# Software-pipelined routing: expert routing moved one block step later, interleaved with the GRU chain on VectorE, with logits moved from T2 to T1

A Trainium2 kernel in raw Bass, reviewed for correctness before it was run.

## The reference

~~~python
import numpy as np
import jax
import jax.numpy as jnp
def _softmax(x, axis=-1):
    return jax.nn.softmax(x, axis=axis)
def _gelu(x):
    return jax.nn.gelu(x, approximate=True)
def _silu(x):
    return jax.nn.silu(x)
def _sigmoid(x):
    return jax.nn.sigmoid(x)
def _layernorm(x, axis=-1, eps=1e-05):
    m = jnp.mean(x, axis=axis, keepdims=True)
    v = jnp.var(x, axis=axis, keepdims=True)
    return (x - m) / jnp.sqrt(v + eps)
def _scatter_add(tgt, idx, src, axis=0):
    return tgt.at[idx].add(src)
def _segment_sum(src, seg, n):
    return jax.ops.segment_sum(src, seg, n)
kernel_name = 'mk_seq_preln_d1_jaxref_r8_c0f5d7'
def setup_inputs(seed: int=0):
    np.random.seed(seed)
    _w = jnp.asarray
    def _L0_attn_setup():
        import jax, jax.numpy as jnp
        import numpy as np
        EPS = 1e-08
        def log_g(x):
            return jnp.where(x >= 0, jnp.log(jax.nn.relu(x) + 0.5 + EPS), -jax.nn.softplus(-x) + EPS)
        key = jax.random.key(seed)
        k_x, k_w = jax.random.split(key)
        B, S, D, H = (8, 512, 128, 128)
        x_t = jax.random.normal(k_x, (B, S, D), dtype=jnp.float32)
        std = np.sqrt(2.0 / (5.0 * (3 * H)))
        W = jax.random.normal(k_w, (3 * H, D), dtype=jnp.float32) * std
        return {'x_t': x_t, 'W': W}
    _L0_attn_in = _L0_attn_setup()
    def _L0_ffn_setup():
        import jax, jax.numpy as jnp
        import numpy as np
        B, S, D, E, F = (2, 256, 128, 8, 512)
        key = jax.random.key(seed)
        k1, k2, k3, k4 = jax.random.split(key, 4)
        x = jax.random.normal(k1, (B, S, D), dtype=jnp.float32)
        gate_w = jax.random.normal(k2, (E, D), dtype=jnp.float32) * 0.02
        w1 = jax.random.normal(k3, (E, D, F), dtype=jnp.float32) * 0.02
        w2 = jax.random.normal(k4, (E, F, D), dtype=jnp.float32) * 0.02
        return {'x': x, 'gate_w': gate_w, 'w1': w1, 'w2': w2}
    _L0_ffn_in = _L0_ffn_setup()
    _d = {'L0_attn_x_t': _L0_attn_in['x_t'], 'L0_attn_W': _L0_attn_in['W'], 'L0_ffn_gate_w': _L0_ffn_in['gate_w'], 'L0_ffn_w1': _L0_ffn_in['w1'], 'L0_ffn_w2': _L0_ffn_in['w2']}
    _x0 = _d['L0_attn_x_t']
    _d['L0_attn_x_t'] = jax.random.normal(jax.random.fold_in(jax.random.key(seed), 1), (16, 256, 128), dtype=_x0.dtype)
    del _x0
    return _d
def reference(L0_attn_x_t, L0_attn_W, L0_ffn_gate_w, L0_ffn_w1, L0_ffn_w2):
    def _L0_attn_ref(x_t, W):
        import jax, jax.numpy as jnp
        import numpy as np
        EPS = 1e-08
        def log_g(x):
            return jnp.where(x >= 0, jnp.log(jax.nn.relu(x) + 0.5 + EPS), -jax.nn.softplus(-x) + EPS)
        H = W.shape[0] // 3
        gates = jnp.einsum('bsd,hd->bsh', x_t, W)
        f_gate = gates[..., :H]
        i_gate = gates[..., H:2 * H]
        hidden = gates[..., 2 * H:]
        diff = jax.nn.softplus(-f_gate) - jax.nn.softplus(-i_gate)
        log_f = -jax.nn.softplus(diff)
        log_i = -jax.nn.softplus(-diff)
        log_tilde_h = log_g(hidden)
        log_values = log_i + log_tilde_h
        log_coeffs = log_f
        a_star = jnp.cumsum(log_coeffs + EPS, axis=1)
        log_h0_plus_b_star = jax.lax.cumlogsumexp(log_values - a_star, axis=1)
        h_t = jnp.exp(a_star + log_h0_plus_b_star)
        return h_t
    def _L0_ffn_ref(x, gate_w, w1, w2):
        import jax, jax.numpy as jnp
        import numpy as np
        B, S, D, E, F = (2, 256, 128, 8, 512)
        b, s, d = x.shape
        n_experts = w1.shape[0]
        tokens = x.reshape(-1, d)
        logits = tokens @ gate_w.T
        expert_ids = jnp.argmax(logits, axis=-1)
        dispatch = jax.nn.one_hot(expert_ids, n_experts, dtype=tokens.dtype)
        h = jnp.einsum('td,edf->etf', tokens, w1)
        h = jax.nn.gelu(h, approximate=False)
        out_e = jnp.einsum('etf,efd->etd', h, w2)
        out = jnp.einsum('etd,te->td', out_e, dispatch)
        return out.reshape(b, s, d)
    x = L0_attn_x_t
    x = x + _L0_attn_ref(_layernorm(x, axis=-1), L0_attn_W)
    x = x + _L0_ffn_ref(_layernorm(x, axis=-1), L0_ffn_gate_w, L0_ffn_w1, L0_ffn_w2)
    return x
_drawn_inputs = setup_inputs
def setup_inputs(seed=0):
    import zlib
    import numpy as np
    out = dict(_drawn_inputs(seed))
    spreads = {}
    factors = {}
    for name, (base, spread) in spreads.items():
        noise = np.random.default_rng([zlib.crc32(name.encode()), seed]).standard_normal(out[name].shape)
        drawn = base * np.exp(spread * noise) if base else spread * noise
        out[name] = jnp.asarray(drawn.astype(out[name].dtype))
    for name, factor in factors.items():
        out[name] = (out[name] * factor).astype(out[name].dtype)
    return out
~~~

## The kernel before

This version passed the check below.

~~~python
import concourse.bass as bass
from concourse import mybir
from contextlib import ExitStack
def build_gru_and_routed_ffn(nc, x_in, W_in, gate_w_in, w1_in, w2_in, out):
    f32, bf16, i32 = mybir.dt.float32, mybir.dt.bfloat16, mybir.dt.int32
    ALU, ACT, AX = mybir.AluOpType, mybir.ActivationFunctionType, mybir.AxisListType
    P = 128
    B, S, D = x_in.shape
    H = W_in.shape[0] // 3
    E, _, F = w1_in.shape
    T = B * S
    NT = T // P
    BT = 4
    N = BT * P
    NB = NT // BT
    FC = F // P
    NS = NT + E - 1
    GROUP = 3
    NG = NS // GROUP
    RING = 6
    REGION = T + P
    NO_TOKEN = 2 * T
    LN_EPS, EPS = 1e-5, 1e-8
    x_tiles = x_in.rearrange("b s d -> (b s) d").rearrange("(n p) d -> p n d", p=P)
    out_rows = out.rearrange("b s d -> (b s) d")
    rows = nc.dram_tensor("rows_by_expert", (E * REGION, D + 1), f32, kind="Internal").ap()
    ctx = ExitStack()
    with ctx:
        def sb(name, shape, dt=f32):
            return ctx.enter_context(nc.sbuf_tensor(name, shape, dt))
        def sem(name):
            return ctx.enter_context(nc.semaphore(name))
        ident = sb("ident", [P, P])
        ones = sb("ones", [P, P], bf16)
        before = sb("before", [P, P], bf16)
        neg_half = sb("neg_half", [P, BT])
        ln_eps = sb("ln_eps", [P, BT])
        eps = sb("eps", [P, 1])
        scan_ones = sb("scan_ones", [P, E])
        prefer_first = sb("prefer_first", [P, E])
        region_at = sb("region_at", [P, E])
        slot_no = sb("slot_no", [1, NS])
        filler = sb("filler", [P, D + 1])
        W_nat = sb("W_nat", [P, 3, D])
        WT = sb("WT", [P, 3, H])
        gw_nat = sb("gw_nat", [E, D])
        gw_sum = sb("gw_sum", [E, 1])
        gw_mean = sb("gw_mean", [E, 1])
        gw_cen = sb("gw_cen", [E, D])
        gwT = sb("gwT", [P, E])
        w1 = sb("w1", [P, E * F])
        w1h = sb("w1h", [P, E * F], bf16)
        w1l = sb("w1l", [P, E * F], bf16)
        w2 = sb("w2", [P, E * FC * D])
        x = sb("x", [P, NT, D])
        row = sb("row", [P, NT, D + 1])
        st = sb("st", [P, 2, BT, 6])
        mv = sb("mv", [P, 2, BT, 2])
        ve = sb("ve", [P, 2, BT])
        rstd = sb("rstd", [P, NB, BT])
        xn = sb("xn", [P, 2, BT, D])
        xnT = sb("xnT", [P, 4, N])
        L = sb("L", [P, 2, 3, N])
        G = sb("G", [P, 2, N])
        ls = sb("ls", [P, 2, 3, N])
        nd = sb("nd", [P, 2, N])
        sp = sb("sp", [P, 2, N])
        FS = sb("FS", [P, 2, 2, N])
        val = sb("val", [P, 2, N])
        h = sb("h", [P, 2, N])
        lg_h = sb("lg_h", [P, BT, E])
        lg = sb("lg", [P, BT, E])
        best = sb("best", [P, BT])
        tied = sb("tied", [P, BT, E])
        pref = sb("pref", [P, BT, E])
        bestp = sb("bestp", [P, BT])
        O = sb("O", [P, 2, BT, E], bf16)
        Osum = sb("Osum", [P, E])
        run = sb("run", [P, NB + 1, E], bf16)
        placed = sb("placed", [P, BT, E])
        sel = sb("sel", [P, BT, E])
        place = sb("place", [P, 2, BT], i32)
        n_f = sb("n_f", [1, E])
        n_up = sb("n_up", [1, E], i32)
        nt_i = sb("nt_i", [1, E], i32)
        nt = sb("nt", [1, E])
        cs = sb("cs", [1, E])
        fill_f = sb("fill_f", [1, E])
        fill_at = sb("fill_at", [1, E], i32)
        past = sb("past", [1, NS, E])
        past_nt = sb("past_nt", [1, NS, E])
        e_of = sb("e_of", [1, NS])
        base = sb("base", [1, NS])
        in_e = sb("in_e", [1, NS])
        e_row = sb("e_row", [1, NS])
        at_f = sb("at_f", [1, NS])
        slot_at = sb("slot_at", [1, NS], i32)
        slot_w = sb("slot_w", [1, NS], i32)
        xg = [sb(f"xg{n}", [P, D + 1]) for n in range(NS)]
        st2 = sb("st2", [P, NS, 6])
        mv2 = sb("mv2", [P, NS, 2])
        ve2 = sb("ve2", [P, NS])
        rstd2 = sb("rstd2", [P, NS])
        xn2 = sb("xn2", [P, 3, D])
        xh = sb("xh", [P, 3, P], bf16)
        xl = sb("xl", [P, 3, P], bf16)
        hid = sb("hid", [P, 3, F])
        yo = [sb(f"yo{k}", [P, D]) for k in range(RING)]
        T1 = ctx.enter_context(nc.psum_tensor("T1", [P, 512], f32))
        T2 = ctx.enter_context(nc.psum_tensor("T2", [P, 512], f32))
        gates = [ctx.enter_context(nc.psum_tensor(f"gates{k}", [P, 3, N], f32)) for k in range(2)]
        PU = [gates[0][:, k, :] for k in range(3)]
        PY = [gates[1][:, k, 0:D] for k in range(3)]
        PX = [T1[:, 0:P], T2[:, 0:P]]
        names = """ident_zero ident_done before_one before_done pool_consts dve_consts W_loaded gw_loaded w1_loaded
        w2_loaded gw_steps gw_centred WT_ready WT_sb stats ve_done rstd_done norm xT_ready xT_sb gates_done absd expd
        lnd ls_done nd_done ad_done spe_done sp_done logF_done F_done g_done v_done scan_done hb_ready x2_done
        lg_ready route pref_done onehot run_done rank_ready place_done w1h_done w1l_done
        n_ready table fillers_ready slots_ready fillers_stored stats2 aggr2 ve2_done rstd2_done norm2 xg_turned
        xh_done xl_done up_done gelu_done down_done y_done""".split()
        s = {n: sem(n) for n in names}
        x_loaded = [sem(f"x_loaded{b}") for b in range(NB)]
        rows_scattered = [sem(f"rows_scattered{q}") for q in range(2)]
        rows_loaded = [sem(f"rows_loaded{g}") for g in range(NG)]
        scattered = [sem(f"scattered{k}") for k in range(RING)]
        def wait(eng, name, value):
            if type(value) is not int or value > 0:
                eng.wait_ge(s[name] if type(name) is str else name, value)
        def is_block(b):
            return 0 <= b < NB
        STEPS = range(-3, NB + 2)
        FFN_STEPS = range(-6, NS + 4)
        def is_slot(n):
            return 0 <= n < NS
        block = ctx.enter_context(nc.Block())
        @block.sync
        def _(sp):
            sp.dma_start(x[:, 0:BT, :], x_tiles[:, 0:BT, :]).then_inc(x_loaded[0], 16)
            sp.dma_start(W_nat[:], W_in.rearrange("(g p) d -> p g d", p=P)).then_inc(s["W_loaded"], 16)
            sp.dma_start(gw_nat[:], gate_w_in).then_inc(s["gw_loaded"], 16)
            for b in range(1, NB):
                sp.dma_start(x[:, b * BT:(b + 1) * BT, :], x_tiles[:, b * BT:(b + 1) * BT, :]).then_inc(x_loaded[b], 16)
            sp.dma_start(w1[:].rearrange("p (e f) -> p e f", e=E), w1_in.rearrange("e d f -> d e f")).then_inc(s["w1_loaded"], 16)
            sp.dma_start(w2[:].rearrange("p (e c d) -> p e c d", e=E, c=FC),
                         w2_in.rearrange("e (c p) d -> p e c d", p=P)).then_inc(s["w2_loaded"], 16)
            sp.wait_ge(s["fillers_ready"], 1)
            for e in range(E):
                at = sp.value_load(fill_at[0:1, e:e + 1], min_val=e * REGION, max_val=e * REGION + T)
                sp.dma_start(rows[bass.ds(at, P), :], filler[:]).then_inc(s["fillers_stored"], 16)
            sp.wait_ge(s["slots_ready"], 1)
            sp.wait_ge(s["fillers_stored"], 16 * E)
            for q in range(2):
                sp.wait_ge(rows_scattered[q], 16 * NT // 2)
            for n in range(NS):
                at = sp.value_load(slot_at[0:1, n:n + 1], min_val=0, max_val=E * REGION - P)
                sp.dma_start(xg[n][:], rows[bass.ds(at, P), :]).then_inc(rows_loaded[n // GROUP], 16)
        @block.gpsimd
        def _(pool):
            pool.memset(ident[:], 0.0).then_inc(s["ident_zero"], 1)
            pool.memset(before[:], 1.0).then_inc(s["before_one"], 1)
            pool.memset(neg_half[:], -0.5)
            pool.memset(ln_eps[:], LN_EPS)
            pool.memset(filler[:], 0.0)
            pool.wait_ge(s["ident_zero"], 1)
            pool.affine_select(out=ident[:], in_=ident[:], compare_op=ALU.not_equal, fill=1.0, base=0,
                               pattern=[[-1, P]], channel_multiplier=1).then_inc(s["ident_done"], 1)
            pool.iota(prefer_first[:], [[-1, E]], base=E, channel_multiplier=0, allow_small_or_imprecise_dtypes=True)
            pool.iota(region_at[:], [[REGION, E]], base=0, channel_multiplier=0, allow_small_or_imprecise_dtypes=True)
            pool.iota(slot_no[:], [[1, NS]], base=0, channel_multiplier=0, allow_small_or_imprecise_dtypes=True)
            pool.iota(row[:, :, D:D + 1].rearrange("p t a -> p (t a)").bitcast(i32), [[P, NT]], base=0, channel_multiplier=1)
            pool.wait_ge(s["before_one"], 1)
            pool.affine_select(out=before[:], in_=before[:], compare_op=ALU.is_gt, fill=0.0, base=0,
                               pattern=[[1, P]], channel_multiplier=-1).then_inc(s["pool_consts"], 1)
            pool.wait_ge(s["pool_consts"], 1)
            pool.iota(filler[:, D:D + 1].bitcast(i32), [[0, 1]], base=NO_TOKEN, channel_multiplier=0).then_inc(s["pool_consts"], 1)
            last_row = pool.to_reg(E * REGION - 1)
            last_token = pool.to_reg(T - 1)
            def scatter_rows(b, t0, t1):
                for t in range(t0, t1):
                    pool.indirect_dma_start(rows, bass.IndirectOffsetOnAxis(place[:, b % 2, t:t + 1], 0), row[:, b * BT + t, :],
                                            None, bounds_check=last_row, oob_is_err=False).then_inc(rows_scattered[b % 2], 16)
            for i in STEPS:
                if is_block(b := i - 1):
                    wait(pool, "F_done", b + 1)
                    pool.tensor_tensor(G[:, b % 2], G[:, b % 2], FS[:, b % 2, 1], ALU.add).then_inc(s["g_done"], 1)
                if is_block(b := i):
                    wait(pool, "ls_done", b + 1)
                    wait(pool, "logF_done", b - 1)
                    pool.tensor_tensor(nd[:, b % 2], ls[:, b % 2, 0], ls[:, b % 2, 1], ALU.subtract).then_inc(s["nd_done"], 1)
                if is_block(b := i - 2):
                    wait(pool, "place_done", b + 1)
                    scatter_rows(b, 0, 2)
                if is_block(b := i + 3):
                    q = b % 2
                    wait(pool, "stats", 2 * b + 2)
                    pool.tensor_tensor(ve[:, q], mv[:, q, :, 1], ln_eps[:], ALU.add).then_inc(s["ve_done"], 1)
                    wait(pool, "ve_done", b + 1)
                    pool.tensor_tensor(rstd[:, b], ve[:, q], neg_half[:], ALU.pow).then_inc(s["rstd_done"], 1)
                if is_block(b := i - 2):
                    scatter_rows(b, 2, BT)
            for n in FFN_STEPS:
                if is_slot(n - 4):
                    r = (n - 4) % RING
                    pool.wait_ge(s["y_done"], n - 3)
                    pool.indirect_dma_start(out_rows, bass.IndirectOffsetOnAxis(xg[n - 4][:, D:D + 1].bitcast(i32), 0), yo[r][:],
                                            None, bounds_check=last_token, oob_is_err=False).then_inc(scattered[r], 16)
                if (n + 6) % GROUP == 0 and is_slot(n + 6):
                    g = (n + 6) // GROUP
                    c = slice(g * GROUP, (g + 1) * GROUP)
                    wait(pool, "aggr2", g + 1)
                    pool.tensor_tensor(ve2[:, c], mv2[:, c, 1], ln_eps[:, 0:GROUP], ALU.add).then_inc(s["ve2_done"], 1)
                    wait(pool, "ve2_done", g + 1)
                    pool.tensor_tensor(rstd2[:, c], ve2[:, c], neg_half[:, 0:GROUP], ALU.pow).then_inc(s["rstd2_done"], 1)
            for r in range(RING):
                pool.wait_ge(scattered[r], 16 * ((NS - 1 - r) // RING + 1))
        @block.scalar
        def _(act):
            act.preload_act_table_set("natural_log_exp_and_others")
            act.wait_ge(s["WT_ready"], 1)
            act.activation(WT[:].rearrange("p g h -> p (g h)"), T1[:, 0:3 * H], ACT.Copy)
            act.activation(gwT[:], T1[:, 3 * H:3 * H + E], ACT.Copy).then_inc(s["WT_sb"], 1)
            act.wait_ge(s["dve_consts"], 1)
            for i in STEPS:
                if is_block(b := i + 2):
                    wait(act, "xT_ready", b + 1)
                    wait(act, "lg_ready", b - 3)
                    act.activation(xnT[:, b % 4], T2[:], ACT.Copy).then_inc(s["xT_sb"], 1)
                if is_block(b := i + 1):
                    q = b % 2
                    wait(act, "gates_done", b + 1)
                    wait(act, "ls_done", b - 1)
                    act.activation(L[:, q, 2], gates[q][:, 2, :], ACT.Relu, scale=-1.0)
                    act.activation(L[:, q, 0:2], gates[q][:, 0:2, :], ACT.Abs).then_inc(s["absd"], 1)
                    wait(act, "v_done", b - 1)
                    act.activation(G[:, q], gates[q][:, 2, :], ACT.Relu)
                    wait(act, "absd", b + 1)
                    act.activation(L[:, q], L[:, q], ACT.Exp, scale=-1.0).then_inc(s["expd"], 1)
                if is_block(b := i):
                    q = b % 2
                    wait(act, "ad_done", b + 1)
                    act.activation(sp[:, q], sp[:, q], ACT.Exp, scale=-1.0).then_inc(s["spe_done"], 1)
                    wait(act, "spe_done", b + 1)
                    act.activation(sp[:, q], sp[:, q], ACT.Ln, bias=1.0).then_inc(s["sp_done"], 1)
                if is_block(b := i + 1):
                    q = b % 2
                    wait(act, "expd", b + 1)
                    act.activation(L[:, q], L[:, q], ACT.Ln, bias=1.0).then_inc(s["lnd"], 1)
                if is_block(b := i):
                    q = b % 2
                    wait(act, "logF_done", b + 1)
                    wait(act, "scan_done", b - 1)
                    act.activation(FS[:, q], ls[:, q, 1:3], ACT.Exp, bias=eps[:, 0:1]).then_inc(s["F_done"], 1)
                if i == NB - 1:
                    act.wait_ge(s["w1_loaded"], 16)
                if i >= NB - 1:
                    for c in ([0], [1, 2], [3])[i - NB + 1]:
                        c4 = slice(c * E * F // 4, (c + 1) * E * F // 4)
                        act.activation(w1h[:, c4], w1[:, c4], ACT.Copy).then_inc(s["w1h_done"], 1)
            act.preload_act_table_set("gelu_and_others")
            for n in FFN_STEPS:
                if is_slot(n):
                    wait(act, "up_done", n + 1)
                    wait(act, "down_done", n - 2)
                    act.activation(hid[:, n % 3], PU[n % 3], ACT.Gelu).then_inc(s["gelu_done"], 1)
                if is_slot(m := n + 2):
                    wait(act, "xg_turned", m + 1)
                    wait(act, "up_done", m - 2)
                    act.activation(xh[:, m % 3], PX[m % 2], ACT.Copy).then_inc(s["xh_done"], 1)
        @block.vector
        def _(dve):
            dve.memset(ones[:], 1.0)
            dve.memset(eps[:], EPS)
            dve.memset(scan_ones[:], 1.0)
            dve.memset(run[:, 0], 0.0).then_inc(s["dve_consts"], 1)
            dve.wait_ge(s["gw_loaded"], 16)
            dve.tensor_reduce(gw_sum[:], gw_nat[:], AX.X, ALU.add).then_inc(s["gw_steps"], 1)
            dve.wait_ge(s["gw_steps"], 1)
            dve.tensor_scalar(gw_mean[:], gw_sum[:], 1.0 / D, None, ALU.mult).then_inc(s["gw_steps"], 1)
            dve.wait_ge(s["gw_steps"], 2)
            dve.tensor_scalar(gw_cen[:], gw_nat[:], gw_mean[:, 0:1], None, ALU.subtract).then_inc(s["gw_centred"], 1)
            routed = [0]
            def after(ins):
                routed[0] += 1
                ins.then_inc(s["route"], 1)
                dve.wait_ge(s["route"], routed[0])
            def tiles_of(ap):
                return ap.unsqueeze(1).to_broadcast([P, BT, E])
            def experts_of(ap):
                return ap.unsqueeze(2).to_broadcast([P, BT, E])
            for i in STEPS:
                if is_block(b := i):
                    q = b % 2
                    wait(dve, "lnd", b + 1)
                    dve.scalar_tensor_tensor(ls[:, q].rearrange("p g n -> p (g n)"),
                                             gates[q][:].rearrange("p g n -> p (g n)"), 0.0,
                                             L[:, q].rearrange("p g n -> p (g n)"), ALU.min, ALU.subtract).then_inc(s["ls_done"], 1)
                if is_block(b := i - 1):
                    q = b % 2
                    wait(dve, "g_done", b + 1)
                    dve.scalar_tensor_tensor(val[:, q], FS[:, q, 0], 1.0, G[:, q], ALU.subtract, ALU.mult).then_inc(s["v_done"], 1)
                    wait(dve, "v_done", b + 1)
                    for n in range(N // S):
                        c = slice(n * S, (n + 1) * S)
                        ins = dve.tensor_tensor_scan(h[:, q, c], FS[:, q, 0, c], val[:, q, c], 0.0, ALU.mult, ALU.subtract)
                    ins.then_inc(s["scan_done"], 1)
                if is_block(b := i + 3):
                    wait(dve, x_loaded[b], 16)
                    for t in range(BT):
                        ins = dve.bn_stats(st[:, b % 2, t], x[:, b * BT + t])
                    ins.then_inc(s["stats"], 1)
                if is_block(b := i):
                    wait(dve, "nd_done", b + 1)
                    dve.tensor_scalar(sp[:, b % 2].bitcast(i32), nd[:, b % 2].bitcast(i32), 0x7FFFFFFF, None, ALU.bitwise_and).then_inc(s["ad_done"], 1)
                if is_block(b := i + 3):
                    wait(dve, "stats", 2 * b + 1)
                    for t in range(BT):
                        ins = dve.bn_aggr(mv[:, b % 2, t], st[:, b % 2, t])
                    ins.then_inc(s["stats"], 1)
                if is_block(b := i - 1):
                    c = slice(b * BT, (b + 1) * BT)
                    wait(dve, "hb_ready", b + 1)
                    dve.tensor_tensor(row[:, c, 0:D], x[:, c, :], T1[:].rearrange("p (t d) -> p t d", t=BT), ALU.add).then_inc(s["x2_done"], 1)
                    wait(dve, "lg_ready", b + 1)
                    after(dve.tensor_tensor(lg_h[:], T2[:, BT * E:2 * BT * E].rearrange("p (t e) -> p t e", t=BT),
                                            experts_of(rstd[:, b]), ALU.mult))
                    after(dve.tensor_tensor(lg[:], T2[:, 0:BT * E].rearrange("p (t e) -> p t e", t=BT), lg_h[:], ALU.add))
                    after(dve.tensor_reduce(best[:], lg[:], AX.X, ALU.max))
                    after(dve.tensor_tensor(tied[:], lg[:], experts_of(best[:]), ALU.is_equal))
                    dve.tensor_tensor(pref[:], tied[:], tiles_of(prefer_first[:]), ALU.mult).then_inc(s["pref_done"], 1)
                if is_block(b := i):
                    q = b % 2
                    wait(dve, "sp_done", b + 1)
                    dve.scalar_tensor_tensor(ls[:, q, 1], nd[:, q], 0.0, sp[:, q], ALU.min, ALU.subtract).then_inc(s["logF_done"], 1)
                if is_block(b := i - 1):
                    wait(dve, "pref_done", b + 1)
                    after(dve.tensor_reduce(bestp[:], pref[:], AX.X, ALU.max))
                    dve.tensor_tensor(O[:, b % 2], pref[:], experts_of(bestp[:]), ALU.is_equal).then_inc(s["onehot"], 1)
                if is_block(b := i + 3):
                    wait(dve, "rstd_done", b + 1)
                    wait(dve, "xT_ready", b - 1)
                    for t in range(BT):
                        ins = dve.tensor_scalar(xn[:, b % 2, t], x[:, b * BT + t], mv[:, b % 2, t, 0:1], rstd[:, b, t:t + 1],
                                                ALU.subtract, ALU.mult)
                    ins.then_inc(s["norm"], 1)
                if is_block(b := i - 1):
                    q = b % 2
                    wait(dve, "onehot", b + 1)
                    after(dve.tensor_reduce(Osum[:], O[:, q].rearrange("p t e -> p e t"), AX.X, ALU.add))
                    dve.tensor_tensor(run[:, b + 1], run[:, b], Osum[:], ALU.add).then_inc(s["run_done"], 1)
                    wait(dve, "rank_ready", b + 1)
                    after(dve.tensor_tensor(placed[:], T1[:, 0:BT * E].rearrange("p (t e) -> p t e", t=BT),
                                            tiles_of(region_at[:]), ALU.add))
                    after(dve.tensor_tensor(sel[:], placed[:], O[:, q], ALU.mult))
                    wait(dve, rows_scattered[q], 16 * BT * (b // 2))
                    with nc.allow_low_precision("whole numbers below 2**24"):
                        dve.tensor_reduce(place[:, q], sel[:], AX.X, ALU.add).then_inc(s["place_done"], 1)
            def per_slot(ap):
                return ap.unsqueeze(1).to_broadcast([1, NS, E])
            dve.wait_ge(s["n_ready"], 1)
            after(dve.tensor_copy(n_f[:], T2[0:1, 0:E]))
            dve.tensor_scalar(n_up[:], n_f[:], float(P - 1), None, ALU.add)
            after(dve.tensor_tensor(fill_f[:], n_f[:], region_at[0:1, :], ALU.add))
            dve.tensor_copy(fill_at[:], fill_f[:]).then_inc(s["fillers_ready"], 1)
            after(dve.tensor_scalar(nt_i[:], n_up[:], 7, None, ALU.arith_shift_right))
            after(dve.tensor_copy(nt[:], nt_i[:]))
            after(dve.tensor_tensor_scan(cs[:], scan_ones[0:1, :], nt[:], 0.0, ALU.mult, ALU.add))
            after(dve.tensor_tensor(past[:], per_slot(cs[:]), slot_no[:].unsqueeze(2).to_broadcast([1, NS, E]), ALU.is_le))
            dve.tensor_reduce(e_of[:], past[:], AX.X, ALU.add)
            after(dve.tensor_tensor(past_nt[:], past[:], per_slot(nt[:]), ALU.mult))
            dve.tensor_scalar(e_row[:], e_of[:], float(REGION), None, ALU.mult)
            after(dve.tensor_reduce(base[:], past_nt[:], AX.X, ALU.add))
            dve.tensor_scalar(slot_w[:], e_of[:], float(E - 1), float(F), ALU.min, ALU.mult)
            after(dve.tensor_tensor(in_e[:], slot_no[:], base[:], ALU.subtract))
            after(dve.scalar_tensor_tensor(at_f[:], in_e[:], float(P), e_row[:], ALU.mult, ALU.add))
            dve.tensor_scalar(slot_at[:], at_f[:], fill_f[0:1, E - 1:E], None, ALU.min).then_inc(s["slots_ready"], 1)
            for c in range(4):
                c4 = slice(c * E * F // 4, (c + 1) * E * F // 4)
                dve.wait_ge(s["w1h_done"], c + 1)
                dve.tensor_tensor(w1l[:, c4], w1[:, c4], w1h[:, c4], ALU.subtract).then_inc(s["w1l_done"], 1)
            for n in FFN_STEPS:
                if is_slot(m := n - 3):
                    wait(dve, "down_done", m + 1)
                    if m >= RING:
                        dve.wait_ge(scattered[m % RING], 16 * (m // RING))
                    dve.tensor_tensor(yo[m % RING][:], PY[m % 3], xg[m][:, 0:D], ALU.add).then_inc(s["y_done"], 1)
                if is_slot(m := n + 3):
                    wait(dve, "rstd2_done", m // GROUP + 1)
                    wait(dve, "xg_turned", m - 2)
                    dve.tensor_scalar(xn2[:, m % 3], xg[m][:, 0:D], mv2[:, m, 0:1], rstd2[:, m:m + 1], ALU.subtract, ALU.mult).then_inc(s["norm2"], 1)
                group = (n + 6) % GROUP == 0 and is_slot(n + 6)
                if group:
                    g = (n + 6) // GROUP
                    dve.wait_ge(rows_loaded[g], 16 * GROUP)
                    for m in range(n + 6, n + 6 + GROUP):
                        ins = dve.bn_stats(st2[:, m], xg[m][:, 0:D])
                    ins.then_inc(s["stats2"], 1)
                if is_slot(m := n + 2):
                    wait(dve, "xh_done", m + 1)
                    wait(dve, "up_done", m - 2)
                    dve.tensor_tensor(xl[:, m % 3], PX[m % 2], xh[:, m % 3], ALU.subtract).then_inc(s["xl_done"], 1)
                if group:
                    dve.wait_ge(s["stats2"], g + 1)
                    for m in range(n + 6, n + 6 + GROUP):
                        ins = dve.bn_aggr(mv2[:, m], st2[:, m])
                    ins.then_inc(s["aggr2"], 1)
        @block.tensor
        def _(pe):
            pe.wait_ge(s["ident_done"], 1)
            pe.wait_ge(s["W_loaded"], 16)
            for g in range(3):
                pe.transpose(T1[:, g * H:(g + 1) * H], W_nat[:, g, :], ident[:])
            pe.wait_ge(s["gw_centred"], 1)
            pe.transpose(T1[:, 3 * H:3 * H + E], gw_cen[:], ident[0:E, 0:E]).then_inc(s["WT_ready"], 1)
            for i in STEPS:
                if is_block(b := i - 1):
                    wait(pe, "xT_sb", min(b + 4, NB))
                    for t in range(BT):
                        pe.matmul(T2[:, t * E:(t + 1) * E], xnT[:, b % 4, t * P:(t + 1) * P], gwT[:], start=True, stop=True)
                if is_block(b := i + 2):
                    if b == 0:
                        pe.wait_ge(s["WT_sb"], 1)
                    wait(pe, "xT_sb", b + 1)
                    wait(pe, "ls_done", b - 1)
                    for g in range(2):
                        pe.matmul(gates[b % 2][:, g, :], WT[:, g, :], xnT[:, b % 4], start=True, stop=True)
                if is_block(b := i - 1):
                    wait(pe, "scan_done", b + 1)
                    wait(pe, "place_done", b)
                    for t in range(BT):
                        ins = pe.transpose(T1[:, t * D:(t + 1) * D], h[:, b % 2, t * P:(t + 1) * P], ident[:])
                    ins.then_inc(s["hb_ready"], 1)
                    for t in range(BT):
                        ins = pe.matmul(T2[:, (BT + t) * E:(BT + t + 1) * E], h[:, b % 2, t * P:(t + 1) * P], gwT[:], start=True, stop=True)
                    ins.then_inc(s["lg_ready"], 1)
                if is_block(b := i + 2):
                    pe.matmul(gates[b % 2][:, 2, :], WT[:, 2, :], xnT[:, b % 4], start=True, stop=True).then_inc(s["gates_done"], 1)
                if is_block(b := i - 1):
                    if b == 0:
                        pe.wait_ge(s["pool_consts"], 1)
                        pe.wait_ge(s["dve_consts"], 1)
                    q = b % 2
                    wait(pe, "x2_done", b + 1)
                    wait(pe, "onehot", b + 1)
                    wait(pe, "run_done", b)
                    pe.matmul(T1[:, 0:BT * E], before[:], O[:, q].rearrange("p t e -> p (t e)"), start=True, stop=False)
                    pe.matmul(T1[:, 0:BT * E], ones[:], run[:, b].unsqueeze(1).to_broadcast([P, BT, E]), start=False, stop=False)
                    for t in range(BT - 1):
                        ins = pe.matmul(T1[:, (t + 1) * E:BT * E], ones[:],
                                        O[:, q, t].unsqueeze(1).to_broadcast([P, BT - 1 - t, E]),
                                        start=False, stop=(t == BT - 2))
                    ins.then_inc(s["rank_ready"], 1)
                if is_block(b := i + 3):
                    wait(pe, "norm", b + 1)
                    wait(pe, "onehot", b - 3)
                    wait(pe, "xT_sb", b)
                    for t in range(BT):
                        ins = pe.transpose(T2[:, t * P:(t + 1) * P], xn[:, b % 2, t], ident[:])
                    ins.then_inc(s["xT_ready"], 1)
            pe.wait_ge(s["run_done"], NB)
            pe.matmul(T2[:, 0:E], ones[:], run[:, NB], start=True, stop=True).then_inc(s["n_ready"], 1)
            pe.wait_ge(s["place_done"], NB)
            pe.wait_ge(s["slots_ready"], 1)
            pe.wait_ge(s["w2_loaded"], 16)
            pe.wait_ge(s["w1l_done"], 4)
            first_channel = [None] * NS
            for n in FFN_STEPS:
                if is_slot(n):
                    w = first_channel[n]
                    wait(pe, "xl_done", n + 1)
                    for c in range(FC):
                        o = PU[n % 3][:, c * P:(c + 1) * P]
                        hi, lo = w1h[:, bass.ds(w + c * P, P)], w1l[:, bass.ds(w + c * P, P)]
                        pe.matmul(o, hi, xh[:, n % 3], start=True, stop=False)
                        pe.matmul(o, hi, xl[:, n % 3], start=False, stop=False)
                        ins = pe.matmul(o, lo, xh[:, n % 3], start=False, stop=True)
                    ins.then_inc(s["up_done"], 1)
                if is_slot(m := n + 2):
                    wait(pe, "norm2", m + 1)
                    pe.transpose(PX[m % 2], xn2[:, m % 3], ident[:]).then_inc(s["xg_turned"], 1)
                if is_slot(m := n - 2):
                    w = first_channel[m]
                    wait(pe, "gelu_done", m + 1)
                    if not is_slot(n):
                        wait(pe, "y_done", m - 2)
                    for c in range(FC):
                        ins = pe.matmul(PY[m % 3], hid[:, m % 3, c * P:(c + 1) * P], w2[:, bass.ds(w + c * D, D)],
                                        start=(c == 0), stop=(c == FC - 1))
                    ins.then_inc(s["down_done"], 1)
                if is_slot(m := n + 1) and m % GROUP == 0:
                    _, found = nc.values_load_multi_w_load_instructions(
                        slot_w[0:1, m:m + GROUP], engines=[mybir.EngineType.PE], min_val=0, max_val=(E - 1) * F,
                        skip_runtime_bounds_check_because="VectorE clamps the expert to 0 .. E - 1")
                    first_channel[m:m + GROUP] = found
_INS = ["L0_attn_x_t", "L0_attn_W", "L0_ffn_gate_w", "L0_ffn_w1", "L0_ffn_w2"]
def kernel(**inputs):
    import numpy as _np
    import concourse.bacc as _bacc
    from concourse import mybir as _mybir
    from concourse.bass_utils import run_bass_kernel_spmd as _run
    nc = _bacc.Bacc("TRN2", target_bir_lowering=False, num_devices=1)
    arrays, args = {}, []
    for name in _INS:
        a = _np.ascontiguousarray(inputs[name])
        arrays[f"in_{name}_dram"] = a
        args.append(nc.dram_tensor(f"in_{name}_dram", a.shape, _mybir.dt.from_np(a.dtype), kind="ExternalInput").ap())
    args.append(nc.dram_tensor("out_0_dram", inputs["L0_attn_x_t"].shape, _mybir.dt.float32, kind="ExternalOutput").ap())
    build_gru_and_routed_ffn(nc, *args)
    r = _run(nc, [arrays], core_ids=[0])
    return r.results[0]["out_0_dram"]
~~~

## The change

The routing of each block now runs two steps behind its GRU gates instead of one. Its short dependent VectorE instructions are placed between the long GRU and layernorm instructions, so their latency is hidden. Logits and ranks move into separate columns of T1, which leaves T2 to the layernorm transposes and lets PE drop waits. `xnT` gains a fifth slot, `STEPS` gains one trip, the scatters move one step later, and the w1 high-half copies are spread over the four last steps.

~~~diff
--- before.py
+++ after.py
@@ -58,9 +58,9 @@
         mv = sb("mv", [P, 2, BT, 2])
         ve = sb("ve", [P, 2, BT])
         rstd = sb("rstd", [P, NB, BT])
         xn = sb("xn", [P, 2, BT, D])
-        xnT = sb("xnT", [P, 4, N])
+        xnT = sb("xnT", [P, 5, N])
         L = sb("L", [P, 2, 3, N])
         G = sb("G", [P, 2, N])
         ls = sb("ls", [P, 2, 3, N])
         nd = sb("nd", [P, 2, N])
@@ -114,9 +114,9 @@
         PX = [T1[:, 0:P], T2[:, 0:P]]
         names = """ident_zero ident_done before_one before_done pool_consts dve_consts W_loaded gw_loaded w1_loaded
         w2_loaded gw_steps gw_centred WT_ready WT_sb stats ve_done rstd_done norm xT_ready xT_sb gates_done absd expd
         lnd ls_done nd_done ad_done spe_done sp_done logF_done F_done g_done v_done scan_done hb_ready x2_done
-        lg_ready route pref_done onehot run_done rank_ready place_done w1h_done w1l_done
+        lg_ready route onehot run_done rank_ready place_done w1h_done w1l_done
         n_ready table fillers_ready slots_ready fillers_stored stats2 aggr2 ve2_done rstd2_done norm2 xg_turned
         xh_done xl_done up_done gelu_done down_done y_done""".split()
         s = {n: sem(n) for n in names}
         x_loaded = [sem(f"x_loaded{b}") for b in range(NB)]
@@ -127,9 +127,9 @@
             if type(value) is not int or value > 0:
                 eng.wait_ge(s[name] if type(name) is str else name, value)
         def is_block(b):
             return 0 <= b < NB
-        STEPS = range(-3, NB + 2)
+        STEPS = range(-3, NB + 3)
         FFN_STEPS = range(-6, NS + 4)
         def is_slot(n):
             return 0 <= n < NS
         block = ctx.enter_context(nc.Block())
@@ -186,19 +186,19 @@
                 if is_block(b := i):
                     wait(pool, "ls_done", b + 1)
                     wait(pool, "logF_done", b - 1)
                     pool.tensor_tensor(nd[:, b % 2], ls[:, b % 2, 0], ls[:, b % 2, 1], ALU.subtract).then_inc(s["nd_done"], 1)
-                if is_block(b := i - 2):
+                if is_block(b := i - 3):
                     wait(pool, "place_done", b + 1)
-                    scatter_rows(b, 0, 2)
+                    scatter_rows(b, 0, 1)
                 if is_block(b := i + 3):
                     q = b % 2
                     wait(pool, "stats", 2 * b + 2)
                     pool.tensor_tensor(ve[:, q], mv[:, q, :, 1], ln_eps[:], ALU.add).then_inc(s["ve_done"], 1)
                     wait(pool, "ve_done", b + 1)
                     pool.tensor_tensor(rstd[:, b], ve[:, q], neg_half[:], ALU.pow).then_inc(s["rstd_done"], 1)
-                if is_block(b := i - 2):
-                    scatter_rows(b, 2, BT)
+                if is_block(b := i - 3):
+                    scatter_rows(b, 1, BT)
             for n in FFN_STEPS:
                 if is_slot(n - 4):
                     r = (n - 4) % RING
                     pool.wait_ge(s["y_done"], n - 3)
@@ -223,9 +223,9 @@
             for i in STEPS:
                 if is_block(b := i + 2):
                     wait(act, "xT_ready", b + 1)
                     wait(act, "lg_ready", b - 3)
-                    act.activation(xnT[:, b % 4], T2[:], ACT.Copy).then_inc(s["xT_sb"], 1)
+                    act.activation(xnT[:, b % 5], T2[:], ACT.Copy).then_inc(s["xT_sb"], 1)
                 if is_block(b := i + 1):
                     q = b % 2
                     wait(act, "gates_done", b + 1)
                     wait(act, "ls_done", b - 1)
@@ -252,9 +252,9 @@
                     act.activation(FS[:, q], ls[:, q, 1:3], ACT.Exp, bias=eps[:, 0:1]).then_inc(s["F_done"], 1)
                 if i == NB - 1:
                     act.wait_ge(s["w1_loaded"], 16)
                 if i >= NB - 1:
-                    for c in ([0], [1, 2], [3])[i - NB + 1]:
+                    for c in [i - NB + 1]:
                         c4 = slice(c * E * F // 4, (c + 1) * E * F // 4)
                         act.activation(w1h[:, c4], w1[:, c4], ACT.Copy).then_inc(s["w1h_done"], 1)
             act.preload_act_table_set("gelu_and_others")
             for n in FFN_STEPS:
@@ -286,75 +286,101 @@
             def tiles_of(ap):
                 return ap.unsqueeze(1).to_broadcast([P, BT, E])
             def experts_of(ap):
                 return ap.unsqueeze(2).to_broadcast([P, BT, E])
+            def link(ins):
+                routed[0] += 1
+                ins.then_inc(s["route"], 1)
+            def linked():
+                dve.wait_ge(s["route"], routed[0])
             for i in STEPS:
+                a, routing = i - 2, is_block(i - 2)
                 if is_block(b := i):
                     q = b % 2
                     wait(dve, "lnd", b + 1)
                     dve.scalar_tensor_tensor(ls[:, q].rearrange("p g n -> p (g n)"),
                                              gates[q][:].rearrange("p g n -> p (g n)"), 0.0,
                                              L[:, q].rearrange("p g n -> p (g n)"), ALU.min, ALU.subtract).then_inc(s["ls_done"], 1)
+                if routing:
+                    wait(dve, "lg_ready", a + 1)
+                    link(dve.tensor_tensor(lg_h[:], T1[:, BT * E:2 * BT * E].rearrange("p (t e) -> p t e", t=BT),
+                                           experts_of(rstd[:, a]), ALU.mult))
                 if is_block(b := i - 1):
                     q = b % 2
                     wait(dve, "g_done", b + 1)
                     dve.scalar_tensor_tensor(val[:, q], FS[:, q, 0], 1.0, G[:, q], ALU.subtract, ALU.mult).then_inc(s["v_done"], 1)
+                if routing:
+                    linked()
+                    link(dve.tensor_tensor(lg[:], T1[:, 0:BT * E].rearrange("p (t e) -> p t e", t=BT), lg_h[:], ALU.add))
+                if is_block(b := i - 1):
+                    q = b % 2
                     wait(dve, "v_done", b + 1)
+                    wait(dve, "lg_ready", b - 1)
                     for n in range(N // S):
                         c = slice(n * S, (n + 1) * S)
                         ins = dve.tensor_tensor_scan(h[:, q, c], FS[:, q, 0, c], val[:, q, c], 0.0, ALU.mult, ALU.subtract)
                     ins.then_inc(s["scan_done"], 1)
+                if routing:
+                    linked()
+                    link(dve.tensor_reduce(best[:], lg[:], AX.X, ALU.max))
                 if is_block(b := i + 3):
                     wait(dve, x_loaded[b], 16)
                     for t in range(BT):
                         ins = dve.bn_stats(st[:, b % 2, t], x[:, b * BT + t])
                     ins.then_inc(s["stats"], 1)
+                if routing:
+                    linked()
+                    link(dve.tensor_tensor(tied[:], lg[:], experts_of(best[:]), ALU.is_equal))
                 if is_block(b := i):
                     wait(dve, "nd_done", b + 1)
                     dve.tensor_scalar(sp[:, b % 2].bitcast(i32), nd[:, b % 2].bitcast(i32), 0x7FFFFFFF, None, ALU.bitwise_and).then_inc(s["ad_done"], 1)
+                if routing:
+                    linked()
+                    link(dve.tensor_tensor(pref[:], tied[:], tiles_of(prefer_first[:]), ALU.mult))
                 if is_block(b := i + 3):
                     wait(dve, "stats", 2 * b + 1)
                     for t in range(BT):
                         ins = dve.bn_aggr(mv[:, b % 2, t], st[:, b % 2, t])
                     ins.then_inc(s["stats"], 1)
+                if routing:
+                    linked()
+                    link(dve.tensor_reduce(bestp[:], pref[:], AX.X, ALU.max))
+                    linked()
+                    dve.tensor_tensor(O[:, a % 2], pref[:], experts_of(bestp[:]), ALU.is_equal).then_inc(s["onehot"], 1)
+                if is_block(b := i):
+                    q = b % 2
+                    wait(dve, "sp_done", b + 1)
+                    dve.scalar_tensor_tensor(ls[:, q, 1], nd[:, q], 0.0, sp[:, q], ALU.min, ALU.subtract).then_inc(s["logF_done"], 1)
+                if routing:
+                    wait(dve, "onehot", a + 1)
+                    link(dve.tensor_reduce(Osum[:], O[:, a % 2].rearrange("p t e -> p e t"), AX.X, ALU.add))
+                if is_block(b := i + 3):
+                    wait(dve, "rstd_done", b + 1)
+                    wait(dve, "xT_ready", b - 1)
+                for t in range(BT):
+                    if is_block(b := i + 3):
+                        ins = dve.tensor_scalar(xn[:, b % 2, t], x[:, b * BT + t], mv[:, b % 2, t, 0:1], rstd[:, b, t:t + 1],
+                                                ALU.subtract, ALU.mult)
+                        if t == BT - 1:
+                            ins.then_inc(s["norm"], 1)
+                    if routing and t == 0:
+                        linked()
+                        dve.tensor_tensor(run[:, a + 1], run[:, a], Osum[:], ALU.add).then_inc(s["run_done"], 1)
+                        wait(dve, "rank_ready", a + 1)
+                        link(dve.tensor_tensor(placed[:], T1[:, 64:64 + BT * E].rearrange("p (t e) -> p t e", t=BT),
+                                               tiles_of(region_at[:]), ALU.add))
+                    if routing and t == 1:
+                        linked()
+                        link(dve.tensor_tensor(sel[:], placed[:], O[:, a % 2], ALU.mult))
+                    if routing and t == 2:
+                        linked()
+                        wait(dve, rows_scattered[a % 2], 16 * BT * (a // 2))
+                        with nc.allow_low_precision("whole numbers below 2**24"):
+                            dve.tensor_reduce(place[:, a % 2], sel[:], AX.X, ALU.add).then_inc(s["place_done"], 1)
                 if is_block(b := i - 1):
                     c = slice(b * BT, (b + 1) * BT)
                     wait(dve, "hb_ready", b + 1)
                     dve.tensor_tensor(row[:, c, 0:D], x[:, c, :], T1[:].rearrange("p (t d) -> p t d", t=BT), ALU.add).then_inc(s["x2_done"], 1)
-                    wait(dve, "lg_ready", b + 1)
-                    after(dve.tensor_tensor(lg_h[:], T2[:, BT * E:2 * BT * E].rearrange("p (t e) -> p t e", t=BT),
-                                            experts_of(rstd[:, b]), ALU.mult))
-                    after(dve.tensor_tensor(lg[:], T2[:, 0:BT * E].rearrange("p (t e) -> p t e", t=BT), lg_h[:], ALU.add))
-                    after(dve.tensor_reduce(best[:], lg[:], AX.X, ALU.max))
-                    after(dve.tensor_tensor(tied[:], lg[:], experts_of(best[:]), ALU.is_equal))
-                    dve.tensor_tensor(pref[:], tied[:], tiles_of(prefer_first[:]), ALU.mult).then_inc(s["pref_done"], 1)
-                if is_block(b := i):
-                    q = b % 2
-                    wait(dve, "sp_done", b + 1)
-                    dve.scalar_tensor_tensor(ls[:, q, 1], nd[:, q], 0.0, sp[:, q], ALU.min, ALU.subtract).then_inc(s["logF_done"], 1)
-                if is_block(b := i - 1):
-                    wait(dve, "pref_done", b + 1)
-                    after(dve.tensor_reduce(bestp[:], pref[:], AX.X, ALU.max))
-                    dve.tensor_tensor(O[:, b % 2], pref[:], experts_of(bestp[:]), ALU.is_equal).then_inc(s["onehot"], 1)
-                if is_block(b := i + 3):
-                    wait(dve, "rstd_done", b + 1)
-                    wait(dve, "xT_ready", b - 1)
-                    for t in range(BT):
-                        ins = dve.tensor_scalar(xn[:, b % 2, t], x[:, b * BT + t], mv[:, b % 2, t, 0:1], rstd[:, b, t:t + 1],
-                                                ALU.subtract, ALU.mult)
-                    ins.then_inc(s["norm"], 1)
-                if is_block(b := i - 1):
-                    q = b % 2
-                    wait(dve, "onehot", b + 1)
-                    after(dve.tensor_reduce(Osum[:], O[:, q].rearrange("p t e -> p e t"), AX.X, ALU.add))
-                    dve.tensor_tensor(run[:, b + 1], run[:, b], Osum[:], ALU.add).then_inc(s["run_done"], 1)
-                    wait(dve, "rank_ready", b + 1)
-                    after(dve.tensor_tensor(placed[:], T1[:, 0:BT * E].rearrange("p (t e) -> p t e", t=BT),
-                                            tiles_of(region_at[:]), ALU.add))
-                    after(dve.tensor_tensor(sel[:], placed[:], O[:, q], ALU.mult))
-                    wait(dve, rows_scattered[q], 16 * BT * (b // 2))
-                    with nc.allow_low_precision("whole numbers below 2**24"):
-                        dve.tensor_reduce(place[:, q], sel[:], AX.X, ALU.add).then_inc(s["place_done"], 1)
             def per_slot(ap):
                 return ap.unsqueeze(1).to_broadcast([1, NS, E])
             dve.wait_ge(s["n_ready"], 1)
             after(dve.tensor_copy(n_f[:], T2[0:1, 0:E]))
@@ -411,48 +437,47 @@
                 pe.transpose(T1[:, g * H:(g + 1) * H], W_nat[:, g, :], ident[:])
             pe.wait_ge(s["gw_centred"], 1)
             pe.transpose(T1[:, 3 * H:3 * H + E], gw_cen[:], ident[0:E, 0:E]).then_inc(s["WT_ready"], 1)
             for i in STEPS:
-                if is_block(b := i - 1):
-                    wait(pe, "xT_sb", min(b + 4, NB))
+                if is_block(b := i - 2):
+                    wait(pe, "x2_done", b + 1)
                     for t in range(BT):
-                        pe.matmul(T2[:, t * E:(t + 1) * E], xnT[:, b % 4, t * P:(t + 1) * P], gwT[:], start=True, stop=True)
+                        pe.matmul(T1[:, t * E:(t + 1) * E], xnT[:, b % 5, t * P:(t + 1) * P], gwT[:], start=True, stop=True)
+                    for t in range(BT):
+                        ins = pe.matmul(T1[:, (BT + t) * E:(BT + t + 1) * E], h[:, b % 2, t * P:(t + 1) * P], gwT[:], start=True, stop=True)
+                    ins.then_inc(s["lg_ready"], 1)
                 if is_block(b := i + 2):
                     if b == 0:
                         pe.wait_ge(s["WT_sb"], 1)
                     wait(pe, "xT_sb", b + 1)
                     wait(pe, "ls_done", b - 1)
                     for g in range(2):
-                        pe.matmul(gates[b % 2][:, g, :], WT[:, g, :], xnT[:, b % 4], start=True, stop=True)
+                        pe.matmul(gates[b % 2][:, g, :], WT[:, g, :], xnT[:, b % 5], start=True, stop=True)
+                if is_block(b := i - 2):
+                    q = b % 2
+                    if b == 0:
+                        pe.wait_ge(s["pool_consts"], 1)
+                        pe.wait_ge(s["dve_consts"], 1)
+                    ranks = T1[:, 64:64 + BT * E]
+                    wait(pe, "onehot", b + 1)
+                    wait(pe, "run_done", b)
+                    pe.matmul(ranks, before[:], O[:, q].rearrange("p t e -> p (t e)"), start=True, stop=False)
+                    pe.matmul(ranks, ones[:], run[:, b].unsqueeze(1).to_broadcast([P, BT, E]), start=False, stop=False)
+                    for t in range(BT - 1):
+                        ins = pe.matmul(T1[:, 64 + (t + 1) * E:64 + BT * E], ones[:],
+                                        O[:, q, t].unsqueeze(1).to_broadcast([P, BT - 1 - t, E]),
+                                        start=False, stop=(t == BT - 2))
+                    ins.then_inc(s["rank_ready"], 1)
+                if is_block(b := i + 2):
+                    pe.matmul(gates[b % 2][:, 2, :], WT[:, 2, :], xnT[:, b % 5], start=True, stop=True).then_inc(s["gates_done"], 1)
                 if is_block(b := i - 1):
                     wait(pe, "scan_done", b + 1)
                     wait(pe, "place_done", b)
                     for t in range(BT):
                         ins = pe.transpose(T1[:, t * D:(t + 1) * D], h[:, b % 2, t * P:(t + 1) * P], ident[:])
                     ins.then_inc(s["hb_ready"], 1)
-                    for t in range(BT):
-                        ins = pe.matmul(T2[:, (BT + t) * E:(BT + t + 1) * E], h[:, b % 2, t * P:(t + 1) * P], gwT[:], start=True, stop=True)
-                    ins.then_inc(s["lg_ready"], 1)
-                if is_block(b := i + 2):
-                    pe.matmul(gates[b % 2][:, 2, :], WT[:, 2, :], xnT[:, b % 4], start=True, stop=True).then_inc(s["gates_done"], 1)
-                if is_block(b := i - 1):
-                    if b == 0:
-                        pe.wait_ge(s["pool_consts"], 1)
-                        pe.wait_ge(s["dve_consts"], 1)
-                    q = b % 2
-                    wait(pe, "x2_done", b + 1)
-                    wait(pe, "onehot", b + 1)
-                    wait(pe, "run_done", b)
-                    pe.matmul(T1[:, 0:BT * E], before[:], O[:, q].rearrange("p t e -> p (t e)"), start=True, stop=False)
-                    pe.matmul(T1[:, 0:BT * E], ones[:], run[:, b].unsqueeze(1).to_broadcast([P, BT, E]), start=False, stop=False)
-                    for t in range(BT - 1):
-                        ins = pe.matmul(T1[:, (t + 1) * E:BT * E], ones[:],
-                                        O[:, q, t].unsqueeze(1).to_broadcast([P, BT - 1 - t, E]),
-                                        start=False, stop=(t == BT - 2))
-                    ins.then_inc(s["rank_ready"], 1)
                 if is_block(b := i + 3):
                     wait(pe, "norm", b + 1)
-                    wait(pe, "onehot", b - 3)
                     wait(pe, "xT_sb", b)
                     for t in range(BT):
                         ins = pe.transpose(T2[:, t * P:(t + 1) * P], xn[:, b % 2, t], ident[:])
                     ins.then_inc(s["xT_ready"], 1)
~~~

## The check

The check is the build for the chip, then a run in the instruction-level simulator with its race detector on. The run must end, and the outputs must be finite and agree with the reference within bounds. The ways it can end:

A. it passes
B. a data race: two accesses to the same memory (SBUF, PSUM or DRAM) that nothing orders, a PSUM bank conflict among them
C. a semaphore race: a wait that different increments can meet, or an increment or clear that is not ordered with a wait and can change what the wait sees
D. deadlock or hang: instructions wait on each other for ever, whether the build finds the cycle, the simulator stops, or the run times out
E. NaN or inf turns up in an output or on the way
F. wrong values: finite, but they differ from the reference by more than the check allows
G. a read of memory that was never written or still holds another tile's data, or an access out of bounds
H. the build refuses the kernel: no space, an operand or instruction that the hardware rules do not allow, or a check of the builder such as low-precision accumulation
I. the chip stops the program with an error

## The review, before the run

Write a = i-2 for the block routed in step i.

**T1, the most heavily reused bank.** In step i the order is as follows.
- PE writes logits to columns 0:64 after `wait(pe, "x2_done", b + 1)`, so the residual add of block i-2 has finished reading T1.
- DVE reads 32:64, then 0:32, after `lg_ready` a+1.
- PE writes ranks to 64:96 after `onehot` a+1. That follows both logit reads, each closed by `linked()`.
- DVE reads ranks after `rank_ready`.
- PE transposes h of block i-1 over all of T1 after `place_done` i-1, which is exactly block a's count.
- DVE adds after `hb_ready`, and the cycle repeats.

No PE write overlaps a DVE read in the bank. Nothing with `start=True` falls in T1 between the opening rank matmul and its accumulations; the gates use other banks.

**T2.** Only ACT reads it inside the loop. PE rewrites it for block i+3 after `xT_sb` i+3, which is the copy of block i+2. Dropping the `onehot` wait is sound because DVE no longer reads T2 there. The closing count matmul follows `xT_sb` 8, already observed by PE.

**xnT, five slots.** ACT writes block b = i+2 over block i-3, whose last reader is its logits (`lg_ready` i-2). It waits `lg_ready` b-3 = i-1, which is stricter. That increment comes first in PE step i and needs only `x2_done` from DVE step i-1, so there is no cycle.

**h, two slots.** The scan of block i-1 overwrites block i-3. The new `wait(dve, "lg_ready", b - 1)` asks for i-2, which covers the delayed logits of block i-3.

**Deadlock.**
- DVE's rank wait sits inside the xn loop before `norm`, but PE issues ranks before it waits on `norm`.
- PE reaches ranks through `xT_sb` i+3 (ACT's first instruction of the step) and `ls_done` i+1 (DVE's first).
- DVE's `rstd_done` needs Pool step i, whose scatter wait is on `place_done` from DVE step i-1.
- ACT's `v_done` i comes from DVE after `lg_ready` i-1, which PE gives first.

No loop closes.

**place and the scatters.** Before writing `place[:, a % 2]`, DVE waits 64·(a//2). That is all scatters of earlier same-parity blocks, the latest issued in Pool step a+1. Block a's own scatters cannot have started, so no other increments can satisfy the wait. Each parity ends at 4·64 = 256, matching `16 * NT // 2`. Block 7 scatters at i = 10, the last trip. Row data reaches the scatter through `x2_done`, PE, `lg_ready`, DVE, then `place_done`.

**DVE chain.** Every `link` is followed by `linked()` before its result is read. O is covered by `onehot` before Osum. `run[:, a]` precedes a waited `placed` of the previous step. The removed `pref_done` is replaced by a route link. O's slot is rewritten only after `rank_ready` of two blocks before.

**Constants.** `prefer_first` and `region_at` precede Pool's `rstd_done`, which DVE awaited. PE still waits for `pool_consts` before using `before`.

**Other counts.** ACT's w1h chunks are 0..3 at i = 7..10, giving the four increments that DVE expects. `norm` fires once per block at t = 3. The FFN reuses T1 only after `place_done` 8, and T2 only after `slots_ready`.

**Space.** The new slot adds 2 KiB per partition. The total is about 195,000 bytes, or roughly 197,000 with padding, against the roughly 208 KiB usable that the Trainium skill's page "SBUF — State Buffer" gives. PSUM stays at eight banks.

**Numerics.** The logit formula, operands and rank sums are unchanged; `rstd` has one slot per block, so the later read is valid.

The least trustworthy place is the T1 rotation, since logits, ranks and transposes now share one bank. Its handoffs all close.

Chances: A 91%, B 3%, C 1%, D 2%, E 0.5%, F 1%, G 0.5%, H 1%, I 0%.

Forecast: A

## The result

The version passed the check.

## Why

All numbers use i for a loop trip and a = i-2 for the block routed in it. NB is 8, and the trips run from -3 to 10.

**T1.** This bank now carries logits, ranks and the transposed h, and handoffs between PE and DVE order them.
- PE opens a step with `wait(pe, "x2_done", b + 1)` for block i-2, so the residual add at the end of the previous DVE step has finished reading the bank. No other PE wait covers this: the `norm` counts PE has waited for by then are raised before the add. Without this line, PE could write logits while DVE still reads T1.
- DVE reads the logits after `lg_ready`. PE writes the ranks after `onehot`, which follows both logit reads.
- PE transposes h of block i-1 after `wait(pe, "place_done", b)`, a count of i-1, which is block i-2's increment. One less, and the transposes could overwrite ranks that DVE has not yet read.
- DVE adds the residual after `hb_ready`.

**Deadlock.** Two orderings carry the step.
- On DVE, `rank_ready` is waited for at t == 0 of the xn loop, before `norm` is raised at t == 3. PE issues the ranks before its `wait(pe, "norm", b + 1)`. Had the ranks stood behind that wait, DVE would wait for the ranks and PE for `norm`.
- The residual add is now the last DVE work of a step. Ahead of the `place` write, it would wait for `hb_ready`, whose transposes wait for `place_done` from the later `place` write.

**Reused slots.**
- `xnT`: the copy of block i+2 overwrites block i-3, whose last reader is counted at `lg_ready` i-2. The copy waits for i-1. Even four slots would be covered by that wait, so the fifth is slack rather than what makes the copy safe.
- `h`: the scan of block i-1 overwrites block i-3, which needs `lg_ready` i-2. DVE has already waited for i-1 before `lg_h` in the same step, so the new `wait(dve, "lg_ready", b - 1)` adds no further ordering.
- `place`: DVE waits for `16 * BT * (a // 2)`, every earlier scatter of that parity. The latest of them was issued in Pool's preceding step.
- T2: PE rewrites it after `xT_sb` i+3, ACT's copy of block i+2. Since DVE no longer reads T2 in the loop, the removed `onehot` wait had nothing left to protect.

**Counts at the tail.** Block 7 is routed at i = 9 and scattered at i = 10, so `STEPS` needs its extra trip. Without it, odd parity would stop at 192 while the sync engine waits for 256. The w1h copies give chunks 0 to 3 at i = 7 to 10. The old three-entry tuple would have been indexed out of range at i = 10.

**VectorE chain.** Each `link` is followed by `linked()` before its result is read. Only DVE raises `route`, and each wait asks for the full count so far.

The pass agrees with this account, but no run with a line left out is shown. The slips above follow from the code and were not run. Whether the interleaving saves time is also not shown.

## On a chip

The page "PSUM — Partial Sum Buffer" of the Trainium skill says two engines in one bank and quadrant at the same time raise an error on the chip; the code's waits order the T1 handoffs, but no chip run is shown. The ScalarE page "ScalarE: Activation LUTs" gives measured `exp` errors of up to 165 ULP for inputs in [1,2), so a token with two nearly equal logits could be routed differently on the chip than in the reference; nothing shown measures this. Speed is not shown either.

## The review in hindsight

The forecast was right. The deciding step was walking T1 through one step in order, including the transposes "after `place_done` i-1, which is exactly block a's count". That closed the place it trusted least with counts.

Its deadlock section found that PE "issues ranks before it waits on `norm`", which is the key ordering inside the xn loop. It did not work out the second one: the residual add must follow the `place` write on DVE, because `hb_ready` waits behind `place_done`. The code does this, so the conclusion was unaffected.

It also credited "The new `wait(dve, "lg_ready", b - 1)`" with protecting `h`. The wait before `lg_h`, a few lines earlier in the same DVE step, already asks for one count more. For `xnT` it noted that the wait is "stricter" but not that four slots would then have been enough.

## What to carry to other kernels

When a stage is moved one trip later in a hand-synchronised pipeline, recount each buffer's last reader in the new trip and compare it with the count its next writer waits for. Extend the loop's trips, and check every per-trip list and final semaphore total at the tail. When short chains are interleaved between other work on one engine, list each wait against the increments that come after it on the same queue, and check that the other engine does not need one of those first.
